# A change to a kernel

A Trainium2 kernel in Tile for eight cores. Each change is traced through the code before it is run; then its result is given, and at the end why.

## The inputs

From the reference program:

~~~python
kernel_name = 'mk_adaln_ffn_d1_seqx_r2_156cc9'
~~~

The reference program's inputs, by name, type and shape, before any split over the cores:

~~~text
x: bfloat16 [8, 512, 1024]
cond_1: bfloat16 [8, 1]
L0_cond_Wq: bfloat16 [1024, 1024]
L0_cond_Wk: bfloat16 [1024, 1024]
L0_cond_Wv: bfloat16 [1024, 1024]
L0_cond_Wo: bfloat16 [1024, 1024]
L0_ffn_weight: bfloat16 [1024, 1024]
L0_ffn_bias: bfloat16 [1024]
~~~

## The kernel

This version passes the check below.

~~~python
import concourse.bass as bass
from concourse import dve_ops
from concourse import mybir
from concourse.libnrt import PhysicalAddress, get_dma_mask_from_physical
from concourse.masks import make_identity
from contextlib import ExitStack
BF = mybir.dt.bfloat16
F16 = mybir.dt.float16
F32 = mybir.dt.float32
I32 = mybir.dt.int32
ALU = mybir.AluOpType
ACTF = mybir.ActivationFunctionType
AX = mybir.AxisListType
ENG = mybir.EngineType
GROUPS = [list(range(8))]
CHIP = ("core_a", "core_b", "hbm")
MAGIC16 = 1536.0
OFF = [0, 512, 1024, 896]
PIECES = [
    (0, 0, 512), (0, 512, 512), (1, 0, 256), (1, 256, 256), (1, 512, 256), (1, 768, 256),
    (2, 0, 256), (2, 256, 256), (2, 512, 256), (2, 768, 256),
    (3, 0, 256), (3, 256, 256), (3, 512, 256), (3, 768, 256),
]
OWN = {
    0: [(0, 0, 512)], 1: [(0, 512, 1024)], 3: [(1, 0, 512)], 5: [(1, 512, 1024)], 6: [(2, 0, 512)], 8: [(2, 512, 1024)],
    10: [(3, 0, 512), (3, 512, 768)], 13: [(3, 768, 1024)],
}
R_LO, R_HI = 1e-10, 1e10
TILES = [0, 1, 3, 2]
LOCAL = 2
def input_shard_spec():
    return {
        "x": (CHIP, None, None),
        "cond_1": (CHIP, None),
        "L0_cond_Wk": (CHIP, None),
        "L0_cond_Wv": (CHIP, None),
        "L0_cond_Wo": (CHIP, None),
        "L0_ffn_weight": (CHIP, None),
    }
def kernel(tc, ins, outs):
    nc = tc.nc
    out = outs[0]
    x_d = ins["x"]
    wq_d = ins["L0_cond_Wq"]
    with ExitStack() as es:
        def sb(name, bufs=1, **kw):
            return es.enter_context(tc.tile_pool(name=name, bufs=bufs, **kw))
        cst = sb("const")
        big = sb("big")
        pp = sb("pp")
        wts = sb("wts", 5)
        mid = sb("mid", 3)
        psg = es.enter_context(tc.tile_pool(name="psg", bufs=2, space=bass.MemoryType.PSUM))
        es.enter_context(tc.manual_schedule(engines={ENG.PE, ENG.DVE, ENG.Activation, ENG.Pool}))
        esA = ExitStack()
        early = esA.enter_context(tc.tile_pool(name="early", bufs=1))
        psA = ExitStack()
        psa = psA.enter_context(tc.tile_pool(name="psa", bufs=6, space=bass.MemoryType.PSUM))
        def gtile(name, shape=(128, 512), dt=F32):
            return psg.tile(list(shape), dt, name=name, tag="g")
        x_sb = big.tile([128, 4, 1024], BF, name="x_sb")
        SRC = {1: "L0_cond_Wk", 2: "L0_cond_Wv", 3: "L0_cond_Wo", 4: "L0_ffn_weight"}
        nat = [early.tile([128, 1024], BF, name=f"nat{i}") for i in range(5)]
        wqn = [early.tile([128, 1024], BF, name=f"wqn{j}") for j in range(LOCAL)]
        def load_shard(i, eng):
            eng.dma_start(nat[i][:], ins[SRC[i]][:, :])
        nc.sync.dma_start(x_sb[:, 0, :], x_d[0, 0:128, :])
        nc.scalar.dma_start(x_sb[:, 1, :], x_d[0, 128:256, :])
        nc.sync.dma_start(x_sb[:, 2, :], x_d[0, 256:384, :])
        def load_pair(j, engs):
            for i in range(2):
                h = 4 * j + 2 * i
                engs[i].dma_start(wqn[j][64 * i:64 * i + 64, :], wq_d[64 * h:64 * h + 64, :])
        load_pair(0, (nc.scalar, nc.sync))
        load_shard(1, nc.sync)
        nc.sync.dma_start(x_sb[:, 3, :], x_d[0, 384:512, :])
        pid = nc.sync.partition_id()
        load_pair(1, (nc.sync, nc.sync))
        nc.sync.dma_start(nat[0][:], wq_d[bass.ds(pid * 128, 128), :])
        cond_bc = cst.tile([128, 1], BF, name="cond_bc")
        bias_bc = cst.tile([128, 1024], BF, name="bias_bc")
        warm = cst.tile([128, 512], BF, name="warm")
        nc.vector.memset(warm[:], 0.0)
        ident = cst.tile([128, 128], BF, name="ident")
        make_identity(nc, ident[:])
        ones = cst.tile([128, 128], F32, name="ones")
        nc.vector.memset(ones[:], 1.0)
        scale = cst.tile([128, 1], F32, name="scale")
        magic16 = cst.tile([128, 1], F32, name="magic16")
        nc.vector.memset(magic16[:], MAGIC16)
        unmagic16 = cst.tile([128, 512], F16, name="unmagic16")
        nc.gpsimd.memset(unmagic16[:], -MAGIC16)
        ident16 = cst.tile([128, 128], F16, name="ident16")
        nc.gpsimd.tensor_copy(ident16[:], ident[:])
        v_sb = big.tile([128, 4, 16, 65], BF, name="v_sb")
        nc.gpsimd.memset(v_sb[:, :, :, 64:65], 1.0)
        nc.gpsimd.dma_start(cond_bc[:], ins["cond_1"][:, :].broadcast_to([128, 1]))
        cmask = cst.tile([128, 512], BF, name="cmask")
        nc.gpsimd.memset(cmask[:], 0.0)
        nc.gpsimd.affine_select(
            out=cmask[:, 384:512], in_=cmask[:, 384:512], pattern=[[-1, 128]], compare_op=ALU.is_ge, fill=-3e38,
            base=0, channel_multiplier=1,
        )
        junk = cst.tile([128, 1], F32, name="junk")
        nc.scalar.activation(junk[:], ones[:, 0:1], ACTF.Exp)
        pwm = gtile("pwm")
        for i in range(6):
            nc.tensor.matmul(pwm[:], lhsT=warm[:, 0:128], rhs=warm[:], start=True, stop=True)
        x_t = mid.tile([128, 8, 512], BF, name="x_t", tag="m")
        w_all = [wts.tile([128, 8, 1024], BF, name=f"w_all{i}", tag="w") for i in range(5)]
        w_t = [early.tile([128, 1024], BF, name=f"w_t{i}") for i in range(5)]
        wq_l = [early.tile([128, 1024], BF, name=f"wq_l{j}") for j in range(LOCAL)]
        def transpose8(dst, src, eng, pt):
            for d in range(8):
                nc.tensor.transpose(pt[:, d * 128:(d + 1) * 128], src[:, d * 128:(d + 1) * 128], ident[:])
            eng(dst, pt[:].rearrange("p (d f) -> p d f", d=8))
        def trA(dst, src, eng):
            transpose8(dst, src, eng, psa.tile([128, 1024], BF, name="ptA", tag="a"))
        def trG(dst, src, eng):
            transpose8(dst, src, eng, gtile("pt", (128, 1024), BF))
        def dve(dst, src):
            nc.vector.tensor_copy(dst, src)
        def act(dst, src):
            nc.scalar.copy(dst, src)
        def v8(ap):
            return ap.rearrange("p (d f) -> p d f", d=8)
        q_t = mid.tile([128, 8, 512], BF, name="q_t", tag="m")
        k_t = mid.tile([128, 8, 512], BF, name="k_t", tag="m")
        def proj_t(dst, w, j):
            pq = gtile("pq")
            for d in range(8):
                nc.tensor.matmul(pq[:], lhsT=w(d), rhs=x_t[:, d, :], start=(d == 0), stop=(d == 7))
            nc.vector.tensor_copy(dst[:, j, :], pq[:])
        asum8 = cst.tile([1, 8], F32, name="asum8")
        alpha = cst.tile([128, 1], F32, name="alpha")
        asum = cst.tile([128, 1], F32, name="asum")
        asum1 = cst.tile([1, 1], F32, name="asum1")
        asum_tot = cst.tile([1, 1], F32, name="asum_tot")
        asum_lo = cst.tile([1, 2], F32, name="asum_lo")
        asum_bf = cst.tile([1, 3], BF, name="asum_bf")
        ones_bf = cst.tile([1, 128], BF, name="ones_bf")
        nc.gpsimd.memset(ones_bf[:], 1.0)
        asum_bc = cst.tile([128, 1], F32, name="asum_bc")
        half = cst.tile([128, 2], F32, name="half")
        p_t = pp.tile([128, 8, 2, 1280], BF, name="p_t", offset=0)
        def piece(i, g):
            return w_all[i][:].rearrange("p r f -> p (r f)")[:, 4096 * g:4096 * g + 4096].rearrange(
                "p (h r f) -> p h r f", h=2, r=8
            )
        def pair_w(i, j):
            w = piece(i, j // 4).rearrange("p h r (e d) -> p h (r e) d", d=4)
            c = 128 * (j % 4)
            return lambda d: w[:, d // 4, c:c + 128, d % 4]
        def K(j):
            proj_t(k_t, pair_w(1, j), j)
        def Q(j):
            proj_t(q_t, (lambda d: wq_l[j][:, d * 128:(d + 1) * 128]) if j < LOCAL else pair_w(0, j), j)
        pv = {}
        def v_mm(t, h, d0=0, d1=8, ps=None):
            if (t, h) not in pv:
                pv[t, h] = gtile("pv")[:] if ps is None else ps("pv")[:, 0, :]
            for d in range(d0, d1):
                nc.tensor.matmul(
                    pv[t, h], lhsT=x_t[:, d, t * 128:(t + 1) * 128],
                    rhs=w_all[2][:, 4 * h:4 * h + 4, d * 128:(d + 1) * 128], start=(d == 0), stop=(d == 7),
                )
            if d1 == 8:
                (act if t or h else dve)(v_sb[:, t, 8 * h:8 * h + 8, 0:64], pv.pop((t, h)).rearrange("p (h e) -> p h e", h=8))
        with tc.collective(
            replica_groups=GROUPS, shared_outs=[*[w[:] for w in w_all], asum8[:]], sems=8,
        ) as cc:
            recv = cc.sems
            def w_send(i):
                inc = cc.remote_dma_broadcast_einops(
                    w_all[i][:], w_t[i][:], remote_sem=recv[i], repeat="R p f -> S p R f"
                )
                cc.wait_inc(recv[i], inc, acquire=[w_all[i][:]])
            def piece_send(i, g):
                sem = recv[i + 6 * g]
                inc = cc.remote_dma_broadcast_einops(
                    piece(i, g), w_t[i][:, 512 * g:512 * g + 512].rearrange("p (h f) -> p h f", h=2),
                    remote_sem=sem, repeat="R p h f -> S p h R f",
                )
                cc.wait_inc(sem, inc, acquire=[piece(i, g)])
            def tr_pieces(i):
                dst = w_t[i][:].rearrange("p (g h e d) -> p g h d e", g=2, h=2, d=4)
                pt = psa.tile([128, 8, 2, 64], BF, name="ptP", tag="a")
                for d in range(8):
                    nc.tensor.transpose(
                        pt[:, d, :, :].rearrange("p g f -> p (g f)"), nat[i][:, d * 128:(d + 1) * 128], ident[:]
                    )
                src = pt[:].rearrange("p (h d) g e -> p g h d e", h=2)
                nc.scalar.copy(dst[:, 0, 0], src[:, 0, 0])
                nc.vector.tensor_copy(dst[:, 0, 1], src[:, 0, 1])
                return lambda: nc.vector.tensor_copy(dst[:, 1], src[:, 1])
            def tr_both(dst, src):
                for h, eng in enumerate((act, dve)):
                    pt = psa.tile([128, 512], BF, name="ptB", tag="a")
                    for d in range(4):
                        nc.tensor.transpose(
                            pt[:, d * 128:(d + 1) * 128], src[:, (4 * h + d) * 128:(4 * h + d + 1) * 128], ident[:]
                        )
                    eng(dst[:, 4 * h:4 * h + 4, :], pt[:].rearrange("p (d f) -> p d f", d=4))
            trA(x_t[:, :, 0:128], x_sb[:, 0, :], dve)
            for t in range(1, 3):
                tr_both(x_t[:, :, t * 128:(t + 1) * 128], x_sb[:, t, :])
            tr_both(v8(wq_l[0]), wqn[0])
            odd_k = tr_pieces(1)
            piece_send(1, 0)
            pq0 = gtile("pq0")
            def q0(c, ds):
                for d in ds:
                    nc.tensor.matmul(
                        pq0[:, c], lhsT=wq_l[0][:, d * 128:(d + 1) * 128], rhs=x_t[:, d, c],
                        start=(d == 0), stop=(d == 7),
                    )
            q0(slice(0, 384), range(5))
            tr_both(x_t[:, :, 384:512], x_sb[:, 3, :])
            q0(slice(0, 384), range(5, 8))
            tr_both(v8(wq_l[1]), wqn[1])
            q0(slice(384, 512), range(8))
            nc.vector.tensor_scalar(scale[:], cond_bc[:], 4.0, 0.125, ALU.min, ALU.mult)
            nc.vector.tensor_copy(q_t[:, 0, :], pq0[:])
            odd_q = tr_pieces(0)
            piece_send(0, 0)
            odd_k()
            piece_send(1, 1)
            odd_q()
            piece_send(0, 1)
            load_shard(2, nc.gpsimd)
            load_shard(4, nc.gpsimd)
            load_shard(3, nc.gpsimd)
            nc.gpsimd.dma_start(bias_bc[:], ins["L0_ffn_bias"][:].unsqueeze(0).broadcast_to([128, 1024]))
            Q(1)
            K(0)
            K(1)
            psA.close()
            psS = ExitStack()
            pss = psS.enter_context(
                tc.tile_pool(name="pss", bufs=3, space=bass.MemoryType.PSUM, reuse_waits="tile")
            )
            def stile(name):
                return pss.tile([128, 2, 512], F32, name=name, tag="s")
            def scores(j):
                for blocks in ((0,), (1, 3), (2,)):
                    s = stile("s")
                    c = 0
                    for kb in blocks:
                        n = 512 - 128 * kb
                        for i in range(2):
                            nc.tensor.matmul(
                                s[:, i, c:c + n],
                                lhsT=k_t[64 * i:64 * i + 64, j, kb * 128:(kb + 1) * 128],
                                rhs=q_t[64 * i:64 * i + 64, j, kb * 128:512],
                                start=True, stop=True,
                            )
                        c += n
                    o = OFF[blocks[0]]
                    nc.scalar.activation(p_t[:, j, :, o:o + c], s[:, :, 0:c], ACTF.Exp, scale=scale[:])
                    for kb in blocks:
                        o = OFF[kb]
                        nc.gpsimd.affine_select(
                            out=p_t[:, j, :, o:o + 128], in_=p_t[:, j, :, o:o + 128],
                            pattern=[[0, 2], [1, 128]], compare_op=ALU.is_ge, fill=0.0, base=0, channel_multiplier=-1,
                        )
            scores(0)
            Q(2)
            K(2)
            scores(1)
            todo = [(i, b) for i in (2, 3, 4) for b in range(16)]
            def dve_blocks(n):
                for _ in range(n):
                    i, b = todo.pop(0)
                    r, c = 32 * (b // 4), 32 * (b % 4)
                    nc.vector.transpose(v8(w_t[i])[c:c + 32, :, r:r + 32], v8(nat[i])[r:r + 32, :, c:c + 32])
            dve_blocks(6)
            for j in range(3, 8):
                if j == 5:
                    nc.vector.tensor_reduce(asum_tot[:], asum8[:], AX.X, ALU.add)
                    rest = asum_tot[:]
                    for i in range(3):
                        nc.vector.tensor_copy(asum_bf[:, i:i + 1], rest)
                        if i < 2:
                            nc.vector.tensor_tensor(asum_lo[:, i:i + 1], rest, asum_bf[:, i:i + 1], ALU.subtract)
                            rest = asum_lo[:, i:i + 1]
                Q(j)
                if j == 3:
                    nc.vector.tensor_reduce(asum[:], nat[4][:], AX.X, ALU.add, apply_absolute_value=True)
                if j == 4:
                    ps_a = pss.tile([128, 512], F32, name="ps_a", tag="s")
                    nc.tensor.matmul(ps_a[0:1, 0:1], lhsT=asum[:], rhs=ones[:, 0:1], start=True, stop=True)
                    nc.vector.tensor_copy(asum1[:], ps_a[0:1, 0:1])
                    inc = cc.remote_dma_broadcast_einops(
                        asum8[:], asum1[:], remote_sem=recv[5], repeat="R p f -> S p (R f)"
                    )
                    cc.wait_inc(recv[5], inc, acquire=[asum8[:]])
                if j == 6:
                    ps_b = pss.tile([128, 512], F32, name="ps_b", tag="s")
                    nc.tensor.matmul(ps_b[:, 0:3], lhsT=ones_bf[:], rhs=asum_bf[:], start=True, stop=True)
                    nc.vector.tensor_reduce(asum_bc[:], ps_b[:, 0:3], AX.X, ALU.add)
                    nc.vector.tensor_scalar(alpha[:], asum_bc[:], 1.0 / (1024.0 * 1024.0), 1e-5, ALU.mult, ALU.max)
                    nc.vector.tensor_scalar(half[:, 0:1], alpha[:], 0.5, None, ALU.mult)
                    nc.vector.tensor_scalar(half[:, 1:2], alpha[:], -0.5, None, ALU.mult)
                dve_blocks(3 if j == 3 else 4)
                if j == 4:
                    w_send(2)
                if j == 6:
                    w_send(3)
                if j == 7:
                    scores(6)
                K(j)
                dve_blocks({3: 3, 7: 8}.get(j, 4))
                if j < 7:
                    scores(j - 1)
            assert not todo
            v_mm(0, 0, 0, 4)
            scores(7)
            v_mm(0, 0, 4, 8)
            nc.vector.tensor_scalar(nat[4][:], w_t[4][:], half[:, 1:2], None, ALU.is_lt)
            nc.vector.scalar_tensor_tensor(
                w_t[4][:], w_t[4][:], half[:, 0:1], nat[4][:], ALU.is_gt, ALU.subtract
            )
            w_send(4)
            v_mm(0, 1)
        esA.close()
        late = sb("late", reuse_waits="tile")
        a_nat = [late.tile([128, 16, 64], BF, name=f"a_nat{t}") for t in range(4)]
        rl = cst.tile([128, 4, 16], F32, name="rl")
        def attend(t):
            for g in range(2):
                po = stile("po")
                pov = po[:, :, 0:260].rearrange("p b (h e) -> p b h e", h=4)
                for h8 in range(8):
                    h = 8 * g + h8
                    for kb in range(t + 1):
                        o = OFF[kb] + (t - kb) * 128
                        nc.tensor.matmul(
                            pov[:, h8 // 4, h8 % 4, :], lhsT=p_t[:, h // 4 + 4 * (h % 2), h % 4 // 2, o:o + 128], rhs=v_sb[:, kb, h, :],
                            start=(kb == 0), stop=(kb == t),
                        )
                gs = slice(8 * g, 8 * g + 8)
                nc.vector.reciprocal(rl[:, t, gs].rearrange("p (b h) -> p b h", b=2), pov[:, :, :, 64])
                nc.vector.tensor_tensor(
                    a_nat[t][:, gs, :].rearrange("p (b h) e -> p b h e", b=2), pov[:, :, :, 0:64],
                    rl[:, t, gs].rearrange("p (b h) -> p b h", b=2).unsqueeze(3).broadcast_to([128, 2, 4, 64]), ALU.mult,
                )
        for t in range(4):
            nc.gpsimd.tensor_tensor(x_sb[:, t, :], x_sb[:, t, :], bias_bc[:], ALU.add)
        a_t = late.tile([128, 8, 512], BF, name="a_t")
        todo = [(t, b) for t in TILES for b in range(16)]
        def a_cols(t):
            return TILES.index(t) * 128
        def a_blocks(n):
            for _ in range(n):
                t, b = todo.pop(0)
                r, c = 32 * (b // 4), 32 * (b % 4)
                nc.vector.transpose(
                    a_t[c:c + 32, :, a_cols(t) + r:a_cols(t) + r + 32],
                    v8(a_nat[t][:].rearrange("p h e -> p (h e)"))[r:r + 32, :, c:c + 32],
                )
        v_mm(1, 0, 0, 3)
        attend(0)
        v_mm(1, 0, 3, 8)
        a_blocks(14)
        v_mm(1, 1, ps=stile)
        v_mm(2, 0)
        attend(1)
        a_blocks(18)
        v_mm(2, 1)
        v_mm(3, 0)
        v_mm(3, 1)
        attend(3)
        attend(2)
        def a_transpose(t):
            transpose8(
                a_t[:, :, a_cols(t):a_cols(t) + 128], a_nat[t][:].rearrange("p h e -> p (h e)"), dve,
                gtile("pt", (128, 1024), BF),
            )
        good = cst.tile([128, 64], F32, name="good")
        cnt = cst.tile([128, 1], F32, name="cnt")
        lf = rl[:].rearrange("p t h -> p (t h)")
        nc.vector.tensor_scalar(good[:], lf, R_HI, None, ALU.is_lt)
        nc.vector.scalar_tensor_tensor(good[:], lf, R_LO, good[:], ALU.is_gt, ALU.mult, accum_out=cnt[:])
        flag = cst.tile([1, 1], I32, name="flag")
        psS.close()
        pw = [[None] * 2 for _ in range(4)]
        psw = es.enter_context(tc.tile_pool(name="psw", bufs=1, space=bass.MemoryType.PSUM, reuse_waits="tile"))
        def wo_mm(t, h, e0=0, e1=8):
            if pw[t][h] is None:
                pw[t][h] = psw.tile([128, 512], F32, name="pw", tag="w", bufs=4)
            for e in range(e0, e1):
                nc.tensor.matmul(
                    pw[t][h][:], lhsT=a_t[:, e, t * 128:(t + 1) * 128],
                    rhs=w_all[3][:, 4 * h:4 * h + 4, e * 128:(e + 1) * 128], start=(e == 0), stop=(e == 7),
                )
        a_blocks(1)
        wo_mm(0, 0)
        wo_mm(0, 1, 0, 1)
        ps_f = psw.tile([128, 256], F32, name="ps_f", tag="f", bufs=2)
        nc.tensor.matmul(ps_f[0:1, 0:1], lhsT=cnt[:], rhs=ones[:, 0:1], start=True, stop=True)
        nc.vector.tensor_scalar(flag[:], ps_f[0:1, 0:1], 8191.5, None, ALU.is_lt)
        qx = [None] * 4
        sc = [None] * 4
        mx = [None] * 4
        qx_t = [None] * 4
        def wo_max(t, h):
            if mx[t] is None:
                mx[t] = late.tile([128, 4], F32, name="mx", bufs=2)
                sc[t] = late.tile([128, 4], F32, name="sc", bufs=4)
            m, s = mx[t], sc[t]
            nc.vector.tensor_reduce(
                m[:, h:h + 1], pw[t][h][:], AX.X, ALU.max, apply_absolute_value=True
            )
            if h == 0:
                nc.vector.tensor_scalar(s[:, 0:1], m[:, 0:1], 1e-5, 1.0 / 127.0, ALU.max, ALU.mult)
            else:
                nc.vector.scalar_tensor_tensor(s[:, 0:1], m[:, h:h + 1], 1.0 / 127.0, s[:, 0:1], ALU.mult, ALU.max)
        a_blocks(2)
        wo_max(0, 0)
        wo_mm(0, 1, 1, 8)
        wo_mm(1, 0, 0, 2)
        a_blocks(2)
        unsafe = nc.values_load(flag[0:1, 0:1], min_val=0, max_val=1)
        with tc.If(unsafe != 0):
            with tc.For_i(0, 2, 1) as odd:
                with tc.For_i(0, 4, 1) as jj:
                    qs = late.tile([128, 512], BF, name="qs")
                    ks = late.tile([128, 512], BF, name="ks")
                    vs = late.tile([128, 4, 3, 65], BF, name="vs")
                    nc.vector.tensor_copy(qs[:].unsqueeze(1), q_t[:, bass.ds(odd * 4 + jj, 1), :])
                    nc.vector.tensor_copy(ks[:].unsqueeze(1), k_t[:, bass.ds(odd * 4 + jj, 1), :])
                    nc.vector.tensor_copy(vs[:], v_sb[:, :, bass.ds(jj * 4 + odd, 3), :])
                    for i in range(2):
                        hs = slice(64 * i, 64 * i + 64)
                        for t in range(4):
                            n = 128 * (t + 1)
                            ps = psw.tile([128, 512], F32, name="ps", tag="f", bufs=2)
                            nc.tensor.matmul(
                                ps[:, 0:n], lhsT=qs[hs, t * 128:n], rhs=ks[hs, 0:n], start=True, stop=True
                            )
                            s2 = late.tile([128, 512], F32, name="s2")
                            nc.vector.scalar_tensor_tensor(
                                s2[:, 0:n], ps[:, 0:n], scale[:], cmask[:, 512 - n:512], ALU.mult, ALU.add
                            )
                            nm = late.tile([128, 1], F32, name="nm")
                            nc.vector.tensor_reduce(nm[:], s2[:, 0:n], AX.X, ALU.max)
                            nc.vector.tensor_scalar(nm[:], nm[:], -1.0, None, ALU.mult)
                            pe = late.tile([128, 512], BF, name="pe")
                            nc.scalar.activation(pe[:, 0:n], s2[:, 0:n], ACTF.Exp, bias=nm[:])
                            pt = gtile("pte", (128, 512), BF)
                            for kb in range(t + 1):
                                ksl = slice(kb * 128, (kb + 1) * 128)
                                nc.tensor.transpose(pt[:, ksl], pe[:, ksl], ident[:])
                            pes = late.tile([128, 512], BF, name="pes")
                            nc.vector.tensor_copy(pes[:, 0:n], pt[:, 0:n])
                            po = psw.tile([128, 65], F32, name="pof", tag="f", bufs=2)
                            for kb in range(t + 1):
                                nc.tensor.matmul(
                                    po[:], lhsT=pes[:, kb * 128:(kb + 1) * 128], rhs=vs[:, kb, 2 * i, :],
                                    start=(kb == 0), stop=(kb == t),
                                )
                            rf = late.tile([128, 1], F32, name="rf")
                            nc.vector.reciprocal(rf[:], po[:, 64:65])
                            nc.vector.tensor_scalar(
                                a_nat[t][:, bass.ds(jj * 4 + odd + 2 * i, 1), :], po[:, 0:64].unsqueeze(1), rf[:], None, ALU.mult
                            )
            for t in range(4):
                a_transpose(t)
            wo_mm(0, 0)
            wo_max(0, 0)
            wo_mm(0, 1)
            wo_mm(1, 0, 0, 2)
        os_w = wts.tile([128, 8, 1024], BF, name="os_w", tag="w")
        rcv = [
            wts.tile([128, 8, 1024], BF, name="rcv0", tag="w"),
            wts.tile([128, 8, 1024], BF, name="rcv1", tag="w"),
            pp.tile([128, 8, 1024], BF, name="rcv2", offset=0),
            pp.tile([128, 8, 1024], BF, name="rcv3", offset=16384),
        ]
        def quant(t):
            s = sc[t]
            nc.vector.reciprocal(s[:, 1:2], s[:, 0:1])
            qx[t] = [late.tile([128, 512], F16, name=f"qx{i}", bufs=2) for i in range(2)]
            for h in range(2):
                nc.scalar.activation(qx[t][h][:], pw[t][h][:], ACTF.Identity, scale=s[:, 1:2], bias=magic16[:])
        def saturate(dst, src):
            nc.vector.custom_op(
                dve_ops.TENSOR_ADD_SAT, out=dst.rearrange("p e f -> p (e f)"), in0=src.rearrange("p e f -> p (e f)"),
                in1=unmagic16[:, 0:128 * src.shape[1]], s0=127.0, s1=-128.0,
            )
        def tq(t, h):
            if h == 0:
                qx_t[t] = [late.tile([128, 4, 128], BF, name=f"qx_t{i}", bufs=2) for i in range(2)]
            pt = gtile("ptq", (128, 4, 128), F16)
            for e in range(4):
                nc.tensor.transpose(pt[:, e, :], qx[t][h][:, e * 128:(e + 1) * 128], ident16[:])
            saturate(qx_t[t][h][:], pt[:])
            if h == 1:
                nc.vector.tensor_tensor(sc[t][:, 2:3], sc[t][:, 0:1], alpha[:], ALU.mult)
        pf = {}
        def ffn_mm(t, c, n, es=range(8), first=True, last=True):
            if (t, c) not in pf:
                pf[t, c] = psw.tile([128, n], F32, name="pf", tag="f", bufs=2)
            for i, e in enumerate(es):
                nc.tensor.matmul(
                    pf[t, c][:], lhsT=lhs_q(t, e), rhs=w_all[4][:, c // 128:(c + n) // 128, e * 128:(e + 1) * 128],
                    start=first and i == 0, stop=last and i == len(es) - 1,
                )
        def lhs_q(t, e):
            per = 8 // len(qx_t[t])
            return qx_t[t][e // per][:, e % per, :]
        def ffn_out(t, c, n):
            nc.vector.scalar_tensor_tensor(
                os_w[:, t, c:c + n], pf[t, c][:], sc[t][:, 2:3], x_sb[:, TILES[t], c:c + n], ALU.mult, ALU.add,
            )
        def ffn(t, c, n):
            ffn_mm(t, c, n)
            ffn_out(t, c, n)
        def ffn_split(t, c, n, halves=(0, 1)):
            cuts = {2: (0, 4, 6, 8), 1: (0, 6, 8)}[len(halves)]
            for i, (lo, hi) in enumerate(zip(cuts, cuts[1:])):
                ffn_mm(t, c, n, range(lo, hi), first=lo == 0, last=hi == 8)
                if i < len(halves):
                    tq(t + 1, halves[i])
            ffn_out(t, c, n)
        wo_max(0, 1)
        quant(0)
        wo_mm(1, 0, 2, 8)
        a_blocks(3)
        wo_max(1, 0)
        wo_mm(1, 1, 0, 5)
        tq(0, 0)
        wo_mm(1, 1, 5, 8)
        tq(0, 1)
        a_blocks(1)
        wo_max(1, 1)
        quant(1)
        a_blocks(5)
        ffn(0, 0, 512)
        a_blocks(2)
        ffn(0, 512, 512)
        wo_mm(2, 0, 0, 5)
        a_blocks(2)
        tq(1, 0)
        wo_mm(2, 0, 5, 8)
        tq(1, 1)
        wo_max(2, 0)
        wo_mm(2, 1)
        a_blocks(4)
        wo_max(2, 1)
        quant(2)
        pf[1, 0] = psw.tile([128, 256], F32, name="pf", tag="w", bufs=4)
        a_blocks(1)
        ffn(1, 0, 256)
        a_blocks(2)
        ffn(1, 256, 256)
        a_blocks(2)
        ffn_split(1, 512, 256, (0,))
        pf[1, 768] = psw.tile([128, 256], F32, name="pf", tag="w", bufs=4)
        a_blocks(2)
        ffn_split(1, 768, 256, (1,))
        a_blocks(2)
        ffn(2, 0, 256)
        a_blocks(1)
        ffn(2, 256, 256)
        assert not todo
        wo_mm(3, 0)
        wo_max(3, 0)
        pw[3] = [pw[3][0]]
        for q in range(2):
            p = psw.tile([128, 256], F32, name="pwq", tag="w", bufs=4)
            pw[3].append(p)
            for e in range(8):
                nc.tensor.matmul(
                    p[:], lhsT=a_t[:, e, 384:512], rhs=w_all[3][:, 4 + 2 * q:6 + 2 * q, e * 128:(e + 1) * 128],
                    start=(e == 0), stop=(e == 7),
                )
            wo_max(3, 1 + q)
        s3 = sc[3]
        nc.vector.reciprocal(s3[:, 1:2], s3[:, 0:1])
        o3 = [pw[3][0][:, 0:256], pw[3][0][:, 256:512], pw[3][1][:], pw[3][2][:]]
        q3 = [late.tile([128, 256], F16, name=f"q3{i}") for i in range(4)]
        qx_t[3] = [late.tile([128, 2, 128], BF, name=f"q3t{i}") for i in range(4)]
        pt3 = [None] * 4
        def act_round(i):
            nc.scalar.activation(q3[i][:], o3[i], ACTF.Identity, scale=s3[:, 1:2], bias=magic16[:])
        def dve_round(i):
            nc.vector.tensor_scalar(q3[i][:], o3[i], s3[:, 1:2], MAGIC16, ALU.mult, ALU.add)
        def t_chunk(i):
            pt3[i] = gtile("ptq3", (128, 2, 128), F16)
            for e in range(2):
                nc.tensor.transpose(pt3[i][:, e, :], q3[i][:, e * 128:(e + 1) * 128], ident16[:])
        def e_chunk(i):
            saturate(qx_t[3][i][:], pt3[i][:])
        act_round(0)
        act_round(1)
        act_round(3)
        dve_round(2)
        ffn(2, 512, 256)
        ffn_mm(2, 768, 256, range(4), last=False)
        t_chunk(2)
        e_chunk(2)
        ffn_mm(2, 768, 256, range(4, 6), first=False, last=False)
        t_chunk(0)
        e_chunk(0)
        ffn_mm(2, 768, 256, range(6, 8), first=False)
        ffn_mm(3, 0, 256, (4, 5), last=False)
        t_chunk(1)
        ffn_out(2, 768, 256)
        e_chunk(1)
        ffn_mm(3, 0, 256, (0, 1), first=False, last=False)
        t_chunk(3)
        e_chunk(3)
        nc.vector.tensor_tensor(s3[:, 2:3], s3[:, 0:1], alpha[:], ALU.mult)
        pf[3, 256] = psw.tile([128, 256], F32, name="pf", tag="w", bufs=4)
        ffn_mm(3, 256, 256, (4, 5, 0, 1), last=False)
        ffn_mm(3, 0, 256, (2, 3, 6, 7), first=False)
        ffn_out(3, 0, 256)
        ffn_mm(3, 256, 256, (2, 3, 6, 7), first=False)
        ffn_out(3, 256, 256)
        ffn(3, 512, 256)
        ffn(3, 768, 256)
        def rows(t):
            return slice(TILES[t] * 128, TILES[t] * 128 + 128)
        with tc.collective(replica_groups=GROUPS, shared_outs=[r[:] for r in rcv], sems=len(PIECES)) as cc:
            for arm in tc.SwitchCoreId([ENG.Pool, ENG.SP], n=128):
                rank = arm.logical % 8
                chip = [PhysicalAddress.from_phys(arm.pa.phys - arm.pa.pnc + c, node_id=arm.node_id_4) for c in range(8)]
                root = next(p for p in chip if p.to_logical() == arm.logical - rank)
                if rank == 0:
                    cc.wait_entry_barrier(synchronizes=[r[:] for r in rcv])
                    total = sum(
                        get_dma_mask_from_physical(p.phys, root.phys).bit_count() for p in chip if p.phys != root.phys
                    )
                    for i, (t, c, n) in enumerate(PIECES):
                        for to, lo, hi in OWN.get(i, ()):
                            nc.sync.dma_start(out[0, rows(to), lo:hi], os_w[:, to, lo:hi])
                        cc.wait_inc(cc.sems[i], total, acquire=[rcv[t][:, :, c:c + n]])
                        nc.sync.dma_start(
                            out[1:8, rows(t), c:c + n].rearrange("b p f -> p b f"), rcv[t][:, 1:8, c:c + n]
                        )
                else:
                    for i, (t, c, n) in enumerate(PIECES):
                        cc.remote_dma(
                            rcv[t][:, rank, c:c + n], os_w[:, t, c:c + n], remote_sem=cc.sems[i],
                            pid=root.pnc, routing_id=root.rid,
                            dma_engine_mask=get_dma_mask_from_physical(arm.pa.phys, root.phys),
                        )
~~~

## The check

Each version is built for the chip and then run in the instruction-level simulator with its race detector on. The run must end, and the outputs must be finite and agree with the reference within bounds. A version can fail by a data race, a semaphore race, a deadlock, NaN or inf, wrong values, a read of memory that it has not written, or a refusal by the build. The simulator fills memory that was never written with NaN and refuses most reads of bytes that still belong to an earlier tile. Tile gives a tile its slot at its first write; tiles of one tag take their slots in the order in which the code first writes them, while other ready work may be reordered; a deadlock over slots is found when the kernel is built. The race detector takes semaphore waits and drains, with what follows from them, as order. Queue order serves between TensorE's matmuls and transposes, except in the row-tile case below; on another engine it does not order a compute instruction's write after an earlier compute instruction's read, whatever the distance. It also counts as data races, when nothing orders them, two engines on one PSUM bank and 32-partition quadrant, reads included; two matmuls from different row tiles of one tiling mode into one bank and quadrant; and two Pool instructions in which different Q7 cores both read or both write the same 16 partitions, the cores being counted from each operand's start partition. A wait on an engine's compute instruction covers its earlier compute instructions. Most reads of SBUF or PSUM bytes last written under another tensor's name are refused, padding included.

## Change 1, to the kernel above

~~~diff
--- before.py
+++ after.py
@@ -374,7 +374,7 @@
         def a_transpose(t):
             transpose8(
                 a_t[:, :, a_cols(t):a_cols(t) + 128], a_nat[t][:].rearrange("p h e -> p (h e)"), dve,
-                gtile("pt", (128, 1024), BF),
+                psw.tile([128, 1024], BF, name="pt", tag="f", bufs=2),
             )
         good = cst.tile([128, 64], F32, name="good")
         cnt = cst.tile([128, 1], F32, name="cnt")
@@ -393,6 +393,7 @@
                     pw[t][h][:], lhsT=a_t[:, e, t * 128:(t + 1) * 128],
                     rhs=w_all[3][:, 4 * h:4 * h + 4, e * 128:(e + 1) * 128], start=(e == 0), stop=(e == 7),
                 )
+        pw[0][0] = gtile("pw")
         a_blocks(1)
         wo_mm(0, 0)
         wo_mm(0, 1, 0, 1)
@@ -447,7 +448,7 @@
                             nc.vector.tensor_scalar(nm[:], nm[:], -1.0, None, ALU.mult)
                             pe = late.tile([128, 512], BF, name="pe")
                             nc.scalar.activation(pe[:, 0:n], s2[:, 0:n], ACTF.Exp, bias=nm[:])
-                            pt = gtile("pte", (128, 512), BF)
+                            pt = psw.tile([128, 512], BF, name="pte", tag="f", bufs=2)
                             for kb in range(t + 1):
                                 ksl = slice(kb * 128, (kb + 1) * 128)
                                 nc.tensor.transpose(pt[:, ksl], pe[:, ksl], ident[:])
~~~

### Trace

1. Hunks in order.
   - `a_transpose`: its [128,1024] BF tile moves from psg tag "g" to psw tag "f", bufs=2.
   - `pw[0][0] = gtile("pw")`: the first Wo accumulator, [128,512] F32, moves from psw tag "w" (4 slots) to psg tag "g" (2 slots).
   - `pte`: the fallback's [128,512] BF transpose tile moves from "g" to "f".

2. Space. Psg has 2 banks and psw has 4 ("w") plus 2 ("f"), for 8 in all. The "f" tiles are at most 512·4 = 2048 bytes (`ps`). `pt` is 1024·2 = 2048 bytes and `pte` is 1024 bytes. The accumulator is 2048 bytes. Each fits one bank, so the total stays at 8.

3. Does `wo_mm(0, 0)` still find a good tile? `if pw[t][h] is None` is now false, and `pw[t][h][:]` is a [128,512] F32 PSUM tile with the same shape and dtype as before. `wo_max` and `quant` read it through the same list entry. Its first writer is the matmul at e=0 with start=True over all 512 columns, so no read precedes a write.

4. Is a "g" slot free at that write? The last "g" tiles are the `pv` of (2,0), (2,1), (3,0) and (3,1). Each is released by an `act` copy into v_sb that comes earlier in program order. None of those copies needs Wo output, so the PE wait for them ends.

5. Who takes "g" while pw[0][0] lives? Its life runs from `wo_mm(0, 0)` through `wo_max(0, 0)`, the If, and `quant(0)`. With `pte` and `a_transpose` moved out, the If writes no new "g" tile. The next "g" tiles are `ptq` from `tq(0, 0)` and then `tq(0, 1)`.
   - The first can take the other slot, whose `pv` is copied.
   - The second needs pw[0][0]'s slot, or the first ptq's if that frees first.
   - `quant(0)` is written before both. It needs only `wo_max(0, 1)`, whose matmuls are earlier on PE, so no cycle forms.

6. Later "g" tiles run ptq(1,0) … ptq(2,1) and four ptq3. They alternate over two slots, each freed by its `saturate`, as before.

7. Tag "w" loses its first tile, so the order shifts. pw01, pw10, pw11 and pw20 take slots 0–3.
   - pw21 takes slot 0 after quant(0), and pf[1,0] takes slot 1 after quant(1).
   - pf[1,768] takes slot 2 after quant(1), and pw30 takes slot 3 after quant(2).
   - pwq0 takes slot 0 after quant(2). pwq1 takes slot 1 after `ffn_out(1,0)`.
   - pf[3,256] takes slot 2 after `ffn_out(1,768)`.

   Each releasing instruction is written before the new tile's first matmul, so the rotation has no backward wait.

8. Tag "f" in the fallback. `ps_f` is read by the `flag` op before `values_load`, so both slots can be free on entry. In the first trip ps takes A, pte takes B and pof takes A.
   - Ps is finished when s2 is written, before pe and pte exist. Pof's need for A therefore meets a completed use.
   - The next ps takes B after the `pes` copy, its pte takes A after the `rf` and a_nat reads, and its pof takes B after its own s2.
   - Eight (i,t) trips make 24 tiles, which is even, so the last pof lands in B.

   At most two "f" tiles are live at any time, so the third allocation never deadlocks.

9. The four `a_transpose` tiles alternate A, B, A, B, each released by its `dve` copy. No `pf` is alive yet, because `ffn(0, 0, 512)` comes after the If. Transposes write BF from BF sources, matching dtypes as before, and VectorE reads them from PSUM.

10. Could a bank conflict arise? The Trainium skill states that two engines on one bank and quadrant at once raise a collision. Pw[0][0] sits alone in a "g" bank while `wo_max(0, 0)` reads it, and PE then writes pw01 and pw10 in "w" banks. The rewrite in the If, `wo_mm(0, 0)`, is the same tile, so Tile orders it after the earlier DVE read, and `quant(0)` follows `wo_max(0, 1)`.

11. Row tiles: `ps` uses 64-row operands at 64·i. Between the last i=0 ps and the first i=1 ps stands a slot release through DVE, so no two row tiles meet unordered in one bank.

12. Weighing. The riskiest access is pw[0][0] held in one of two "g" slots across the If; moving `pte` and `a_transpose` to "f" closes it, with `quant(0)` written before `tq(0, 1)`. No fault was found, and a pass is forecast.

Verdict before the run: it passes the check (chance of passing: 88 in 100).

### Result

The version passed the check.

## Why change 1 passed

A near version deadlocked:

~~~text
concourse.bass_interp.DeadlockException: Deadlock detected!
Tile pte_1108 (needed by I-1069, BassTileLoopBlock from kernel.py::426) is waiting for a slot of tag 'g' of pool 'psg' (bufs=2); only 1 of that tag's slots is held (by pw_1021), but this control-flow block can't start until as many are free as its body uses.
If the tiles on a line above must be live at the same time, raise bufs= for their tag or give some of them another tag.
Core 0 deadlocked waiting for tile slot pte_1108 (space=PSUM, bytes=262144, tag=Some("g_psg_110")) in instruction I-1069
[cut]
~~~

From that version to this one:

~~~diff
--- before.py
+++ after.py
@@ -375,5 +375,5 @@
             transpose8(
                 a_t[:, :, a_cols(t):a_cols(t) + 128], a_nat[t][:].rearrange("p h e -> p (h e)"), dve,
-                gtile("pt", (128, 1024), BF),
+                psw.tile([128, 1024], BF, name="pt", tag="f", bufs=2),
             )
         good = cst.tile([128, 64], F32, name="good")
@@ -449,5 +449,5 @@
                             pe = late.tile([128, 512], BF, name="pe")
                             nc.scalar.activation(pe[:, 0:n], s2[:, 0:n], ACTF.Exp, bias=nm[:])
-                            pt = gtile("pte", (128, 512), BF)
+                            pt = psw.tile([128, 512], BF, name="pte", tag="f", bufs=2)
                             for kb in range(t + 1):
                                 ksl = slice(kb * 128, (kb + 1) * 128)
~~~

The weak point is `pw[0][0] = gtile("pw")`. It takes one of the two psg "g" slots at `wo_mm(0, 0)` and keeps it past the If, because `quant(0)`, its last reader, is written after the If.

The near version kept `pt = gtile("pte", (128, 512), BF)` and the `a_transpose` tile on "g". Its message says that pte was waiting for tag 'g' (bufs=2), that "only 1 of that tag's slots is held (by pw_1021)", and that the block "can't start until as many are free as its body uses". With one slot held, the loop's start waited on a release that only comes after it. The rule comes from the message.

The passing version differs only in those two lines. With `pte` and `pt` on psw tag "f", the If writes no new "g" tile. "f" can meet the rule: before the If it holds only `ps_f`, whose reader, the `flag` op, comes before `values_load`. Inside, `ps`, `pte` and `pof` each end before the second next one is written. After the If, `ptq` takes the other "g" slot first, and `quant(0)` is written before `tq(0, 0)`. The near version was never a program for the chip.

The trace in hindsight. Step 5 decided it: with `pte` and `a_transpose` moved out, "the If writes no new "g" tile" while pw[0][0] lives. Step 8's "both slots can be free on entry" is the condition that the message's rule asks of "f", though the trace never states that rule and argues from tiles live at once. Recounted: 8 banks, 24 "f" tiles per loop trip, and the slot order of step 7 all hold. The pass settles the doubts over slots for "f", "g" and the shifted "w" rotation.

To carry over. When a PSUM tile is moved to another tag and stays live across a Tile If or loop, count the slots that the block's body uses of that tag for new tiles: the block needs that many free before it starts.
